# Row-0 transform moved ahead into the previous image's step (PSUM bank, copy and DMA placement), with the fold schedule spread over more steps

A Trainium2 kernel in raw Bass, reviewed for correctness before it was run.

## The reference

~~~python
import numpy as np
import jax
import jax.numpy as jnp
def _softmax(x, axis=-1):
    return jax.nn.softmax(x, axis=axis)
def _gelu(x):
    return jax.nn.gelu(x, approximate=True)
def _silu(x):
    return jax.nn.silu(x)
def _sigmoid(x):
    return jax.nn.sigmoid(x)
def _layernorm(x, axis=-1, eps=1e-5):
    m = jnp.mean(x, axis=axis, keepdims=True)
    v = jnp.var(x, axis=axis, keepdims=True)
    return (x - m) / jnp.sqrt(v + eps)
def _scatter_add(tgt, idx, src, axis=0):
    return tgt.at[idx].add(src)
def _segment_sum(src, seg, n):
    return jax.ops.segment_sum(src, seg, n)
kernel_name = 'mk_conv_seq_d1_conv_nhwc768_a81cee'
def setup_inputs(seed: int = 0):
    np.random.seed(seed)
    _w = jnp.asarray
    def _rec_inputs():
        import jax
        import jax.numpy as jnp
        _gk = jax.random.key(seed)
        x = -4.65e-05 + 0.9999 * jax.random.normal(jax.random.fold_in(_gk, 1), (4, 128, 128, 768), jnp.float32)
        return x
    x = _rec_inputs()
    def _L0_conv_setup():
        import jax, jax.numpy as jnp
        import numpy as np
        B, H, W, C = (4, 128, 128, 768)
        NUM_BLOCKS = 8
        BLOCK = C // NUM_BLOCKS
        HSF = 1
        SCALE = 0.02
        LAMBD = 0.01
        HARD_FRAC = 1.0
        def softshrink(v, lambd):
            return jnp.where(v > lambd, v - lambd, jnp.where(v < -lambd, v + lambd, 0.0))
        key = jax.random.key(seed)
        ks = jax.random.split(key, 5)
        return {'x': jax.random.normal(ks[0], (B, H, W, C), dtype=jnp.float32), 'w1': SCALE * jax.random.normal(ks[1], (2, NUM_BLOCKS, BLOCK, BLOCK * HSF), dtype=jnp.float32), 'b1': SCALE * jax.random.normal(ks[2], (2, NUM_BLOCKS, BLOCK * HSF), dtype=jnp.float32), 'w2': SCALE * jax.random.normal(ks[3], (2, NUM_BLOCKS, BLOCK * HSF, BLOCK), dtype=jnp.float32), 'b2': SCALE * jax.random.normal(ks[4], (2, NUM_BLOCKS, BLOCK), dtype=jnp.float32)}
    _L0_conv_all = _L0_conv_setup()
    _L0_conv_in = {k: v for k, v in _L0_conv_all.items() if k in ('w1', 'b1', 'w2', 'b2', )}
    del _L0_conv_all
    return {
        "x": x,
        "L0_conv_w1": _L0_conv_in["w1"],
        "L0_conv_b1": _L0_conv_in["b1"],
        "L0_conv_w2": _L0_conv_in["w2"],
        "L0_conv_b2": _L0_conv_in["b2"],
    }
def reference(x, L0_conv_w1, L0_conv_b1, L0_conv_w2, L0_conv_b2):
    import jax
    import jax.numpy as jnp
    def _L0_conv_ref(x, w1, b1, w2, b2):
        import jax, jax.numpy as jnp
        import numpy as np
        B, H, W, C = (4, 128, 128, 768)
        NUM_BLOCKS = 8
        BLOCK = C // NUM_BLOCKS
        HSF = 1
        SCALE = 0.02
        LAMBD = 0.01
        HARD_FRAC = 1.0
        def softshrink(v, lambd):
            return jnp.where(v > lambd, v - lambd, jnp.where(v < -lambd, v + lambd, 0.0))
        bias = x
        dtype = x.dtype
        xf = jnp.fft.rfft2(x.astype(jnp.float32), axes=(1, 2), norm='ortho')
        b, h, wf, c = xf.shape
        xf = xf.reshape(b, h, wf, NUM_BLOCKS, BLOCK)
        total_modes = H * W // 2 + 1
        kept = min(int(total_modes * HARD_FRAC), wf)
        xr = jnp.real(xf[:, :, :kept])
        xi = jnp.imag(xf[:, :, :kept])
        o1r = jax.nn.relu(jnp.einsum('bhwni,nio->bhwno', xr, w1[0]) - jnp.einsum('bhwni,nio->bhwno', xi, w1[1]) + b1[0])
        o1i = jax.nn.relu(jnp.einsum('bhwni,nio->bhwno', xi, w1[0]) + jnp.einsum('bhwni,nio->bhwno', xr, w1[1]) + b1[1])
        o2r = jnp.einsum('bhwno,noi->bhwni', o1r, w2[0]) - jnp.einsum('bhwno,noi->bhwni', o1i, w2[1]) + b2[0]
        o2i = jnp.einsum('bhwno,noi->bhwni', o1i, w2[0]) + jnp.einsum('bhwno,noi->bhwni', o1r, w2[1]) + b2[1]
        o2r = softshrink(o2r, LAMBD)
        o2i = softshrink(o2i, LAMBD)
        if kept < wf:
            pad = [(0, 0), (0, 0), (0, wf - kept), (0, 0), (0, 0)]
            o2r = jnp.pad(o2r, pad)
            o2i = jnp.pad(o2i, pad)
        xc = (o2r + 1j * o2i).reshape(b, h, wf, c)
        out = jnp.fft.irfft2(xc, s=(H, W), axes=(1, 2), norm='ortho').astype(dtype)
        return out + bias
    def _gn(v, G=32, eps=1e-5):
        B_, H_, W_, C_ = v.shape
        g = v.reshape(B_, H_, W_, G, C_ // G)
        m = jnp.mean(g, axis=(1, 2, 4), keepdims=True)
        s = jnp.var(g, axis=(1, 2, 4), keepdims=True)
        return ((g - m) / jnp.sqrt(s + eps)).reshape(v.shape)
    def _ln_c(v, eps=1e-6):
        m = jnp.mean(v, axis=-1, keepdims=True)
        s = jnp.var(v, axis=-1, keepdims=True)
        return (v - m) / jnp.sqrt(s + eps)
    def _ln_t(v, eps=1e-5):
        m = jnp.mean(v, axis=-1, keepdims=True)
        s = jnp.var(v, axis=-1, keepdims=True)
        return (v - m) / jnp.sqrt(s + eps)
    def _to_tokens(v):
        B_, H_, W_, C_ = v.shape
        return v.reshape(B_, H_ * W_, C_)
    def _from_tokens(t, like):
        return t.reshape(like.shape)
    x = _L0_conv_ref(x, L0_conv_w1, L0_conv_b1, L0_conv_w2, L0_conv_b2)
    return x
_drawn_inputs = setup_inputs
def setup_inputs(seed=0):
    import zlib
    import numpy as np
    out = dict(_drawn_inputs(seed))
    spreads = {}
    factors = {'L0_conv_b1': 8.0}
    for name, (base, spread) in spreads.items():
        noise = np.random.default_rng([zlib.crc32(name.encode()), seed]).standard_normal(out[name].shape)
        drawn = base * np.exp(spread * noise) if base else spread * noise
        out[name] = jnp.asarray(drawn.astype(out[name].dtype))
    for name, factor in factors.items():
        out[name] = (out[name] * factor).astype(out[name].dtype)
    return out
~~~

## The kernel before

This version passed the check below.

Parts that the change does not touch are left out, as marked.

~~~python
from contextlib import ExitStack
import concourse.bass as bass
from concourse import mybir
ACT = mybir.ActivationFunctionType
ALU = mybir.AluOpType
F32 = mybir.dt.float32
F32R = mybir.dt.float32r
B, H, W, C = 4, 128, 128, 768
NB = 8
CB = C // NB
LAMBD = 0.01
HC = H // 2 + 1
HS = H // 2 - 1
HALF = 64
KW = W // 2 + 1
PAIRS = 2
STEPS = B * NB // PAIRS
BIG = 128
SMALL = 2 * CB - BIG
CUT = BIG - CB
CG = 4
LINE_SIZES = [CG] * 22 + [2] * 4
LINE_GROUPS = [(sum(LINE_SIZES[:i]), n) for i, n in enumerate(LINE_SIZES)]
NG = len(LINE_GROUPS)
assert sum(LINE_SIZES) == CB and NG % 2 == 0
RING = 5
def packer_a(g):
    return "act" if g < RING + 2 or g % 3 == 2 else "dve"
def packer_h(g):
    if g < RING or g in (10, 16, 22):
        return "act"
    return "dve" if g % 2 else "pool"
def mover(g):
    return "dve" if g >= 4 and g % 2 else "act"
def upto(owner, g, who):
    return sum(owner(i) == who for i in range(g + 1))
PACKED_A = {who: upto(packer_a, NG - 1, who) for who in ("act", "dve")}
PACKED_H = {who: upto(packer_h, NG - 1, who) for who in ("act", "dve", "pool")}
MOVED = {who: upto(mover, NG - 1, who) for who in ("act", "dve")}
UNITS = [(g, g + 1) for g in range(0, NG, 2)]
NUNITS = len(UNITS)
UNIT_OF = {g: i for i, unit in enumerate(UNITS) for g in unit}
GROUP_PAIRS = ([[(6, 7), (8, 9), (10, 11), (12, 13)], [(0, 64), (14, 15), (16, 17), (18, 19)]]
               + [[(k + i, k + i + 1) for i in range(0, 8, 2)] for k in range(20, 60, 8)]
               + [[(60, 61), (62, 63)], [(2, 3), (4, 5)], [(1, None)]])
NU = len(GROUP_PAIRS)
EDGES = 1
PARTS = [(u, h) for u in range(NU) for h in range(-(-len(GROUP_PAIRS[u]) // 2))]
NP = len(PARTS)
LATE = 12
FOLD_ROWS = 10
FOLDS = -(-HALF // FOLD_ROWS)
FOLD_IN = {1: (0, 1, 2), 2: (3,), 3: (4,), 4: (5,), 5: (6,)}
HG = 5
NF = HC // HG
PLAIN = 4
HEAD = HG * PLAIN
TAIL = H - HEAD
FIRST_LINES = 20
STORE_AFTER = (1, 3, 5, 7, 9, 11, 12)
LOAD_ROWS = 16
PIECES = HALF // LOAD_ROWS
STORES = 2 * len(STORE_AFTER)
COLS = {}
_at = 0
for _name, _n in (("fwd_w", W), ("fwd_w_odd", W), ("fwd_h", H), ("inv_h", H), ("inv_w_even", W), ("inv_w_odd", W),
                  ("merge_even", H), ("merge_odd", H)):
    COLS[_name] = (_at, _at + _n)
    _at += _n
TABLE = _at
FWD = 2 * W
MIX = {}
# ... lines 73 to 77 left out
MIXED = _at
def transform_table():
# ... lines 80 to 89 left out
    kh = np.concatenate([np.arange(0, 65), -np.arange(1, 64)])
    fwd_w = np.zeros((128, 128))
    fwd_w[:, 0] = 1.0
    fwd_w[:, 1] = 1.0 - 2.0 * (n % 2)
    fwd_w[:, 2::2] = cos(n, kw)
    fwd_w[:, 3::2] = -sin(n, kw)
    fwd_w_odd = np.zeros((128, 128))
    fwd_w_odd[:, 0:2] = -fwd_w[:, 0:2]
    fwd_w_odd[:, 2::2] = fwd_w[:, 3::2]
    fwd_w_odd[:, 3::2] = -fwd_w[:, 2::2]
    half = np.arange(0, 65)
    fwd_h = np.zeros((128, 128))
# ... lines 102 to 144 left out
def build(nc, x, mix, table, out):
    with ExitStack() as ctx:
        def sb(name, shape, dt=F32):
            return ctx.enter_context(nc.sbuf_tensor(name, shape, dt))
        def sem(name):
            return ctx.enter_context(nc.semaphore(name))
# ... lines 151 to 187 left out
        ps = ctx.enter_context(nc.psum_tensor("ps", [128, 8, 512], F32))
# ... lines 189 to 231 left out
        tail_packed = sem("tail_packed")
        u_done = sem("u_done")
        v_done = sem("v_done")
        uv_ready = sem("uv_ready")
        y_plus = sem("y_plus")
# ... lines 237 to 244 left out
        line_sems = {"act": line_act, "dve": line_dve}
        def mat(name):
            a, b = COLS[name]
            return tab[:, a:b]
        def w1_parts(t):
            if t is w1lo:
                return tuple(t[:, a:a + BIG] for a in (MIX[n][0] for n in ("w1_small_small", "w1_big", "w1_small_big")))
            return t[:, 0:BIG], t[:, BIG:2 * BIG], t[:, 2 * BIG:3 * BIG]
        def w1_sources():
            a, b = MIX["w1_small_small"][0], MIX["w1_small_big"][0]
            return ((slice(a, a + 2 * BIG), slice(0, 2 * BIG)), (slice(b, b + BIG), slice(2 * BIG, 3 * BIG)))
        def mix_part(name):
            a, b = MIX[name]
            return wts[:, a:b]
        Z_BANK, BIG_BANK, SMALL_BANK, OUT_BANK = 0, 1, 3, 4
        E_BANK = OUT_BANK + 1
        ROW0_BANK = 4
        def line_bank(stage, g):
            return (g + ROW0_BANK + 1) % 8 if stage == 0 else g % 8
        def row_bank(g):
            return 2 * ((g + 1) % 4)
        def lines_before(q, stage, g):
            return 2 * NG * q + stage * NG + g
        def moved_count(q, g, who):
            return MOVED[who] * q + upto(mover, g, who)
        def wait_moved(engine, q, g):
            who = mover(g)
            engine.wait_ge(line_sems[who], moved_count(q, g, who))
        def batch_of(g):
            return next(i for i, last in enumerate(STORE_AFTER) if g <= last)
        def batch_part(g):
            return 2 if g == NF - 1 else 1
        def wait_batch(engine, q, g):
            engine.wait_ge(batch_ready[batch_of(g)], 2 * q + 4)
# ... lines 279 to 281 left out
        def line_moves(g):
            c, n = LINE_GROUPS[g]
            return (ydg[0:127, :, c:c + n],
                    ps[0:127, line_bank(0, g), 0:n * 128].rearrange("p (c k) -> p k c", c=n))
        def unit_parts(i):
            unit = UNITS[i]
            c, n = LINE_GROUPS[unit[0]]
            bank, m = line_bank(1, unit[0]), len(unit)
            d = ps[:, bank:bank + m, 0:n * 128]
            if n == CG:
                d = d.rearrange("p b (c k) -> p k (b c)", k=128)
            else:
                d = d.rearrange("p b (c k) -> p k b c", k=128)
            def taken(t):
                t = t[:, :, c:c + m * n]
                return t if n == CG else t.rearrange("p k (b c) -> p k b c", b=m)
            return taken, d[:, 0:HEAD], d[:, HEAD:H]
        def ucopy_of(g):
            a, b = odd_rows(g)
            return ydg[:, a:b, :] if g < PLAIN else ucopy[:, a - HEAD:b - HEAD, :]
        def fold_rows(i):
            return max(FOLD_ROWS * i, 1), min(FOLD_ROWS * i + FOLD_ROWS, HALF)
        def line_pack_moves(p, g):
            c, n = LINE_GROUPS[g]
            return ring[g % RING][:, 0:n, 0:127], xs[p][:, 1:128, c:c + n].rearrange("p h c -> p c h")
        def pack_moves(g, a=0, b=128):
            c, n = LINE_GROUPS[g]
# ... lines 309 to 336 left out
        def small_rows(u):
            return BIG if odds(u) else SMALL
        def odd_rows(g):
            return max(HG * g, 1), min(HG * g + HG, H // 2)
        def mirror(t, a, b):
            return t[:, H - a:H - b:-1, :]
        with nc.Block() as block:
            @block.sync
            def _(sp):
                sp.dma_start(tab[:, 0:FWD], table[:, 0:FWD]).then_inc(fwd_loaded, 16)
                def load_x(n, b, p):
                    src = x[bass.ds(b, 1), :, :, bass.ds(n * CB, CB)].rearrange("o h w c -> (o w) h c")
                    for i in range(PIECES):
                        a, e = i * LOAD_ROWS, (i + 1) * LOAD_ROWS
                        for lo, hi in ((a, e + (e == HALF)), (H + 1 - e, H + 1 - max(a, 1))):
                            sp.dma_start(xs[p][:, lo:hi, :], src[:, lo:hi, :]).then_inc(x_loaded[p][i], 16)
                def load_weights(n):
                    sp.dma_start(wts[:], mix[bass.ds(n, 1)].rearrange("o p c -> (o p) c")).then_inc(weights_loaded, 16)
# ... lines 355 to 358 left out
                def step(t, last):
                    for p in range(PAIRS):
                        q = t * PAIRS + p
                        if p == PAIRS - 1 and not last:
                            sp.wait_ge(shrunk, NP * q + NP)
                            load_weights((q + 1) // B)
# ... lines 365 to 367 left out
                        for g in STORE_AFTER:
                            e = HG * (g + 1)
                            wait_batch(sp, q, g)
                            sp.dma_start(dst[:, a:e, :], xs[p][:, a:e, :]).then_inc(stored[p], 16)
                            lo, hi = H - min(e, H // 2) + 1, H - max(a, 1) + 1
                            sp.dma_start(dst[:, lo:hi, :], xs[p][:, lo:hi, :]).then_inc(stored[p], 16)
                            a = e
                        sp.wait_ge(stored[p], (t + 1) * 16 * STORES)
                        if not last:
                            load_x((q + PAIRS) // B, (q + PAIRS) % B, p)
                with sp.Fori(0, STEPS - 1) as t:
                    step(t, False)
                step(STEPS - 1, True)
            @block.tensor
            def _(pe):
                def forward_lines(q, p):
                    pe.wait_ge(uv_ready, NF * q + NF - 3)
                    wait_batch(pe, q - 1, PLAIN - 1)
                    pe.wait_ge(pairs_folded, FOLDS * (q + 1))
                    pe.matmul(ps[:, ROW0_BANK, 0:CB], mat("fwd_w"), xs[p][:, 0, :],
                              start=True, stop=True).then_inc(row0_done, 1)
                    for g in range(NG):
                        bank = line_bank(0, g)
                        if g == 7:
                            pe.wait_ge(row0_copied, q + 1)
                        elif g > 7:
                            wait_moved(pe, q, g - 8)
                        elif g % 2:
                            pe.wait_ge(uv_ready, NF * q + NF - 3 + (g + 1) // 2)
                        who = packer_a(g)
                        pe.wait_ge(line_pack_sems[who], PACKED_A[who] * q + upto(packer_a, g, who))
                        for j in range(LINE_GROUPS[g][1]):
                            o = ps[:, bank, j * 128:(j + 1) * 128]
                            slot = ring[g % RING][:, j, :]
                            pe.matmul(o[0:HALF], slot[:, 0:HALF], mat("fwd_w"), start=True, stop=True)
                            mm = pe.matmul(o[HALF:127], slot[:, HALF:127], mat("fwd_w_odd"), start=True, stop=True)
                        mm.then_inc(line_done, 1)
                def inverse_lines(q):
                    for g in range(NG):
                        if g >= 8:
                            wait_unit(pe, q, g - 8)
                        who = packer_h(g)
                        pe.wait_ge(pack_sems[who], PACKED_H[who] * q + upto(packer_h, g, who))
                        if g < RING:
                            pe.wait_ge(tail_packed, RING * q + g + 1)
                        for j in range(LINE_GROUPS[g][1]):
                            mm = pe.matmul(ps[:, line_bank(1, g), j * 128:(j + 1) * 128], ring[g % RING][:, j, :],
                                           mat("inv_h"), start=True, stop=True)
                        mm.then_inc(line_done, 1)
                def lines_moved(q):
                    for who in ("act", "dve"):
                        pe.wait_ge(line_sems[who], moved_count(q, NG - 1, who))
                def fwd_big(q, u, h):
                    if u == EDGES and h == 0:
                        pe.wait_ge(edges_copied, q + 1)
                    if h == 0 and u in (1, 2):
                        pe.wait_ge(zbig_ready, NP * q + part_at(u - 1, 0))
                    elif h == 0 and u > 2:
                        pe.wait_ge(zsmall_ready, NU * q + u)
                    elif u > 1:
                        pe.wait_ge(zbig_ready, NP * q + part_at(u, 0))
                    pairs = part_pairs(u, h)
                    for k, kw in enumerate([a for a, _ in pairs] + [b for _, b in pairs if b is not None]):
                        t, s = spectrum(kw)
                        mm = pe.matmul(ps[:, z_bank(u, h), k * H:(k + 1) * H],
                                       t[:, s:s + 2, :].rearrange("p k c -> p (k c)")[:, 0:BIG], mat("fwd_h"),
                                       start=True, stop=True)
                    mm.then_inc(zbig_done, 1)
                def fwd_small(q, u):
                    if u > 1:
                        pe.wait_ge(zbig_ready, NP * q + last_part(u))
                    for k, pair in enumerate(GROUP_PAIRS[u]):
                        for i, kw in enumerate(pair):
                            if kw is not None:
                                t, s = spectrum(kw)
                                mm = pe.matmul(ps[i * SMALL:(i + 1) * SMALL, z_bank(u, "small"), k * H:(k + 1) * H],
                                               t[:, s + 1, CUT:CB], mat("fwd_h"), start=True, stop=True)
                    mm.then_inc(zsmall_done, 1)
                def mix1_whole(q, u):
# ... lines 447 to 451 left out
                    for i in range(halves(u)):
                        cols = slice(i * n, (i + 1) * n)
                        o = ps[:, BIG_BANK + i, 0:n]
                        pe.matmul(o, w1_parts(w1lo)[1], zhi[:, cols], start=True, stop=False)
                        pe.matmul(o, w1_parts(w1hi)[1], zhi[:, cols], start=False, stop=False)
# ... lines 457 to 502 left out
                def mix2_rows(q, u):
                    pe.wait_ge(hsmall_ready, NU * q + u + 1)
                    for h in range(-(-len(evens(u)) // 2)):
                        for o, pair, i, _ in mix2_outputs(u, h):
                            half = slice(i * SMALL, (i + 1) * SMALL)
                            mm = pe.matmul(o, hsmall[half, pair * H:(pair + 1) * H], mix_part("w2_small")[half],
                                           start=False, stop=True, skip_group_check=True)
                        mm.then_inc(mix2_done, 1)
                def merge(q):
                    pe.wait_ge(shrunk, NP * q + part_at(EDGES, 0))
                    pe.wait_ge(bias_done, NP * q + part_at(NU - 3, 0))
                    o = ps[:, E_BANK, 0:2 * CB].rearrange("p (k c) -> p k c", k=2)
                    pe.matmul(o, mat("merge_even"), edge[:, :, 0:CB], start=True, stop=False)
                    pe.matmul(o, mat("merge_odd"), edge[:, :, CB:2 * CB], start=False, stop=True).then_inc(merge_done, 1)
                def keep_warm(q, n):
                    pe.wait_ge(zsmall_ready, NU * q + NU)
                    for i in range(n):
                        pe.matmul(ps[:, Z_BANK, 0:H], mat("inv_h"), mat("fwd_h"), start=True, stop=True)
                def split_rows(o, hi, lo, a, b, cols):
                    yh, yl = yhi[:, a:b, cols], ylo[:, a - HEAD:b - HEAD, cols]
                    pe.matmul(o, lo, yh, start=True, stop=False)
                    pe.matmul(o, hi, yh, start=False, stop=False)
                    return pe.matmul(o, hi, yl, start=False, stop=True)
                def odd_part(q, g, cols):
                    a, b = odd_rows(g)
                    o = ps[:, row_bank(g) + 1, 0:(b - a) * CB].rearrange("p (h c) -> p h c", c=CB)[:, :, cols]
                    return split_rows(o, odd_hi[:], odd_lo[:], HC + a - 1, HC + b - 1, cols)
                def even_part(q, g, cols):
                    o = ps[:, row_bank(g), 0:HG * CB].rearrange("p (h c) -> p h c", c=CB)[:, :, cols]
                    a, b = HG * g, HG * g + HG
                    if g < PLAIN:
                        return pe.matmul(o, mat("inv_w_even"), ydg[:, a:b, cols], start=True, stop=True)
                    return split_rows(o, even_hi[:], even_lo[:], a, b, cols)
                def rows(q, g):
                    if g >= 4:
                        pe.wait_ge(uv_ready, NF * q + NF + g - 3)
                    odd_part(q, g, slice(0, CB)).then_inc(v_done, 1)
                    even_part(q, g, slice(0, CB)).then_inc(u_done, 1)
                def first_rows(q):
                    c = LINE_GROUPS[FIRST_LINES][0]
                    wait_unit(pe, q, FIRST_LINES - 1)
                    pe.wait_ge(inv_lo_ready, 1)
                    odd_part(q, 0, slice(0, c))
                    even_part(q, 0, slice(0, c))
                    wait_unit(pe, q, NG - 1)
                    odd_part(q, 0, slice(c, CB)).then_inc(v_done, 1)
                    even_part(q, 0, slice(c, CB)).then_inc(u_done, 1)
                pe.wait_ge(fwd_loaded, 16)
                pe.wait_ge(cleared, 1)
                with pe.Fori(0, STEPS) as t:
                    for p in range(PAIRS):
                        q = t * PAIRS + p
                        forward_lines(q, p)
                        pe.wait_ge(table_loaded, 16)
                        lines_moved(q)
                        pe.wait_ge(row0_moved, 32 * (q + 1))
                        for it in range(NU):
                            fwd_big(q, it, 0)
                            if it == 1 and p == 0:
                                pe.wait_ge(signs_set, t + 1)
                                pe.wait_ge(w1lo_ready, t + 1)
                            if it == 1:
                                fwd_big(q, it, 1)
                            if it >= 1:
                                mix1_whole(q, it - 1)
                            if it != 1 and (it, 1) in PARTS:
                                fwd_big(q, it, 1)
                            if it >= 2:
                                mix2_whole(q, it - 2)
                            fwd_small(q, it)
                            if it >= 1:
                                mix1_columns(q, it - 1)
                                mix1_rows(q, it - 1)
                            if it >= 2:
                                mix2_rows(q, it - 2)
                        mix2_whole(q, NU - 2)
                        mix2_rows(q, NU - 2)
                        mix1_whole(q, NU - 1)
                        mix1_columns(q, NU - 1)
                        mix1_rows(q, NU - 1)
                        merge(q)
                        mix2_whole(q, NU - 1)
                        mix2_rows(q, NU - 1)
                        keep_warm(q, 5)
                        inverse_lines(q)
                        first_rows(q)
                        for g in range(1, NF):
                            rows(q, g)
            @block.scalar
            def _(act):
                def pack_lines(q, p, g):
                    if g >= RING:
                        act.wait_ge(line_done, lines_before(q, 0, g - RING) + 1)
                    act.copy(*line_pack_moves(p, g)).then_inc(line_packed_act, 1)
                def pack(q, g):
                    act.wait_ge(line_done, lines_before(q, 1, g - RING) + 1)
                    act.copy(*pack_moves(g)).then_inc(packed_act, 1)
                def lines(q, p):
                    for g in range(NG):
                        if mover(g) == "act":
                            act.wait_ge(line_done, lines_before(q, 0, g) + 1)
                            act.copy(*line_moves(g)).then_inc(line_act, 1)
                        n = g + RING
                        if n < NG and packer_a(n) == "act":
                            pack_lines(q, p, n)
                def inverse_lines(q):
                    for g in range(NG):
                        n = g + RING
                        if n < NG and packer_h(n) == "act":
                            pack(q, n)
                        if g == UNITS[UNIT_OF[g]][-1]:
                            taken, head, tail = unit_parts(UNIT_OF[g])
                            act.wait_ge(line_done, lines_before(q, 1, g) + 1)
                            act.copy(taken(ydg[:, 0:HEAD, :]), head).then_inc(head_moved, 1)
                            act.copy(taken(yhi[:, HEAD:H, :]), tail).then_inc(hi_moved, 1)
                def move_row0(q):
                    act.wait_ge(row0_done, q + 1)
                    act.copy(row0[:], ps[:, ROW0_BANK, 0:CB]).then_inc(row0_copied, 1)
                    act.wait_ge(row0_copied, q + 1)
                    act.dma_start(ydg[127:128, :, :], row0[:]).then_inc(row0_moved, 16)
                    act.dma_start(yedge[127:128, 0:4:2, :],
                                  row0[0:2]).then_inc(row0_moved, 16)
                def early_pack(q, g):
                    act.wait_ge(shrunk, NP * q + last_part(NU - 3))
                    act.copy(*pack_moves(g, LATE, 128)).then_inc(packed_act, 1)
                def copy_big(q, u, h):
                    act.wait_ge(zbig_done, NP * q + part_at(u, h))
                    if u == 0 and h == 0:
                        act.wait_ge(y_plus, NF * q + NF)
                        wait_batch(act, q - 1, NF - 1)
                    if u >= 2:
                        act.wait_ge(big_mixed, NU * q + u - 1)
                    k, n, m = len(part_pairs(u, h)) * H, len(evens(u)) * H, halves(u)
                    dst = zbig[u % 2][:, 0:m * n].rearrange("p (i n) -> p i n", i=m)[:, :, 2 * h * H:2 * h * H + k]
                    act.copy(dst, ps[:, z_bank(u, h), 0:m * k].rearrange("p (i n) -> p i n", i=m)).then_inc(zbig_ready, 1)
                def round_big(q, u):
                    act.wait_ge(zbig_ready, NP * q + last_part(u))
# ... lines 640 to 643 left out
                def round_small(q, u):
# ... lines 645 to 648 left out
                    act.copy(zsmall_hi[u % 2][0:r, 0:n],
                             ps[0:r, z_bank(u, "small"), 0:n]).then_inc(zsmall_hi_ready, 1)
                def relu(q, u):
                    n, r, m = len(evens(u)) * H, small_rows(u), halves(u)
                    b1 = mix_part("b1")
                    act.wait_ge(big_mixed, NU * q + u + 1)
                    if u:
                        act.wait_ge(hbig_read, NU * q + u)
                    act.activation(hbig[:, 0:m * n].rearrange("p (i n) -> p i n", i=m),
                                   ps[:, BIG_BANK:BIG_BANK + m, 0:n], ACT.Relu, bias=b1[:, 0:1]).then_inc(hbig_ready, 1)
                    act.wait_ge(small_mixed, NU * q + u + 1)
                    if u:
                        act.wait_ge(mix2_done, NP * q + last_part(u - 1))
                    act.activation(hsmall[0:r, 0:n], ps[0:r, SMALL_BANK, 0:n], ACT.Relu,
                                   bias=b1[0:r, 1:2]).then_inc(hsmall_ready, 1)
                def step(t, last):
                    for p in range(PAIRS):
                        q = t * PAIRS + p
                        move_row0(q)
                        lines(q, p)
                        if p == 0:
                            act.wait_ge(weights_loaded, (t + 1) * 16)
                            a, b = MIX["w1_big"][0], MIX["w2_big"][1]
                            w = wts[CB:BIG, a:b].rearrange("p (i c) -> p i c", i=2)[:, :, 0:CB]
                            act.mul(w, w, -1.0)
                            a = MIX["w1_small_big"][0]
                            w = wts[:, a:a + 2 * BIG].rearrange("p (i c) -> p i c", i=2)[:, :, 0:CB]
                            act.mul(w, w, -1.0).then_inc(signs_set, 1)
                            act.wait_ge(signs_set, t + 1)
                            for w, to in w1_sources():
                                mm = act.copy(w1hi[:, to], wts[:, w])
                            mm.then_inc(w1hi_ready, 1)
                        for it in range(NU + 1):
                            if it < NU:
                                for h in range(2):
                                    if (it, h) in PARTS:
                                        copy_big(q, it, h)
                                round_big(q, it)
                                round_small(q, it)
                            if it == NU:
                                early_pack(q, 0)
                            if it >= 1:
                                relu(q, it - 1)
                        early_pack(q, 1)
                        act.wait_ge(merge_done, q + 1)
                        act.copy(ydg[:, 0:2, :].rearrange("p k c -> p (k c)"),
                                 ps[:, E_BANK, 0:2 * CB]).then_inc(merged, 1)
                        for g in range(2, RING):
                            early_pack(q, g)
                        act.wait_ge(merged, q + 1)
                        act.wait_ge(shrunk, NP * q + NP)
                        inverse_lines(q)
                        if not (last and p == PAIRS - 1):
                            act.wait_ge(pairs_folded, FOLDS * (q + 2))
                            act.wait_ge(line_done, lines_before(q + 1, 0, 0))
                            for g in range(RING):
                                pack_lines(q + 1, 1 - p, g)
                act.wait_ge(cleared, 1)
                act.wait_ge(pairs_folded, FOLDS)
                for g in range(RING):
                    pack_lines(0, 0, g)
                act.wait_ge(table_loaded, 16)
                act.copy(odd_hi[:], mat("inv_w_odd"))
                act.copy(even_hi[:], mat("inv_w_even")).then_inc(inv_hi_ready, 1)
                with act.Fori(0, STEPS - 1) as t:
                    step(t, False)
                step(STEPS - 1, True)
            @block.vector
            def _(dve):
                def fold(q, p, i):
                    a, b = fold_rows(i)
                    xp, xm = xs[p][:, a:b, :], mirror(xs[p], a, b)
                    if i == FOLDS - 1:
                        edges = xs[p][:, 0:HALF + 1:HALF, :]
                        dve.tensor_tensor(edges, edges, edges, ALU.add)
                    dve.tensor_tensor(xp, xp, xm, ALU.add).then_inc(pair_sums, 1)
                    dve.wait_ge(pair_sums, FOLDS * q + i + 1)
                    dve.scalar_tensor_tensor(xm, xm, -2.0, xp, ALU.mult, ALU.add).then_inc(pairs_folded, 1)
                def pack_lines(q, p, g):
                    dve.wait_ge(line_done, lines_before(q, 0, g - RING) + 1)
# ... lines 729 to 732 left out
                def lines(q, p):
                    for g in range(NG):
# ... lines 735 to 737 left out
                        n = g + RING
                        if n < NG and packer_a(n) == "dve":
                            pack_lines(q, p, n)
                def inverse_lines(q):
                    for g in range(NG):
                        n = g + RING
                        if n < NG and packer_h(n) == "dve":
                            pack(q, n)
                        if g == UNITS[UNIT_OF[g]][-1]:
# ... lines 747 to 768 left out
                def shrink(q, u, h):
# ... lines 770 to 780 left out
                    else:
                        wait_batch(dve, q - 1, NF - 1)
                    dve.tensor_tensor(parts(v), d, b2, ALU.add).then_inc(bias_done, 1)
                    dve.wait_ge(bias_done, NP * q + at)
# ... lines 785 to 794 left out
                def add_halves(q, p, g):
                    a, b = odd_rows(g)
                    xm = mirror(xs[p], a, b)
                    u, v = (ps[:, row_bank(g) + i, 0:HG * CB].rearrange("p (h c) -> p h c", c=CB) for i in (0, 1))
                    dve.wait_ge(v_done, NF * q + g + 1)
                    dve.scalar_tensor_tensor(xm, xm, 0.5, v[:, 0:b - a, :], ALU.mult, ALU.add)
                    dve.wait_ge(u_done, NF * q + g + 1)
                    lo = a - HG * g
                    for h in (0, HALF):
                        if HG * g <= h < HG * g + HG:
                            dve.scalar_tensor_tensor(xs[p][:, h, :], xs[p][:, h, :], 0.5, u[:, h - HG * g, :],
                                                     ALU.mult, ALU.add)
                    dve.scalar_tensor_tensor(ucopy_of(g), xs[p][:, a:b, :], 0.5, u[:, lo:lo + b - a, :],
                                             ALU.mult, ALU.add).then_inc(uv_ready, 1)
                def wait_loaded(p, times, i):
# ... lines 810 to 812 left out
                def fold_in(q, t, p, it):
                    for i in FOLD_IN[it]:
                        wait_loaded(1 - p, t + 1 + p, i)
                        fold(q + 1, 1 - p, i)
                def to_mixing(q, t, p):
                    lines(q, p)
                    copy_edges(q)
                    if p == 0:
                        split_weights(t)
                    remainder(q, 0)
                    remainder(q, 1)
                def step(t, last):
                    for p in range(PAIRS):
                        q = t * PAIRS + p
                        fold_next = not (last and p == PAIRS - 1)
                        if fold_next:
                            fold_in(q, t, p, 1)
                        for it in range(2, NU + 2):
                            if it < NU:
                                remainder(q, it)
                            for h in range(2):
                                if (it - 2, h) in PARTS:
                                    shrink(q, it - 2, h)
                            if it in FOLD_IN and fold_next:
                                fold_in(q, t, p, it)
                        dve.wait_ge(merged, q + 1)
                        dve.wait_ge(shrunk, NP * q + NP)
                        for g in range(RING):
                            dve.tensor_copy(*pack_moves(g, 0, LATE)).then_inc(tail_packed, 1)
                        inverse_lines(q)
                        for g in range(NF):
                            add_halves(q, p, g)
                        if fold_next:
                            to_mixing(q + 1, t + p, 1 - p)
                dve.memset(yedge[:], 0.0).then_inc(cleared, 1)
                dve.memset(clamped[0:1, 0:1], 0.0).then_inc(uv_ready, NF)
                dve.memset(clamped[0:1, 1:2], 0.0).then_inc(y_plus, NF)
                for i, ready in enumerate(batch_ready):
                    dve.memset(clamped[0:1, 2 + i:3 + i], 0.0).then_inc(ready, 2)
                dve.wait_ge(uv_ready, NF)
                dve.wait_ge(y_plus, NF)
                for ready in batch_ready:
                    dve.wait_ge(ready, 2)
                dve.wait_ge(cleared, 1)
                for i in range(FOLDS):
                    wait_loaded(0, 1, i)
                    fold(0, 0, i)
                to_mixing(0, 0, 0)
                dve.wait_ge(inv_hi_ready, 1)
                dve.tensor_tensor(odd_lo[:], mat("inv_w_odd"), odd_hi[:], ALU.subtract)
                dve.tensor_tensor(even_lo[:], mat("inv_w_even"), even_hi[:], ALU.subtract).then_inc(inv_lo_ready, 1)
                with dve.Fori(0, STEPS - 1) as t:
                    step(t, False)
                step(STEPS - 1, True)
            @block.gpsimd
            def _(pool):
# ... lines 869 to 873 left out
                def add(q, p, g):
                    a, b = odd_rows(g)
                    pool.wait_ge(uv_ready, NF * q + NF + g + 1)
                    pool.tensor_tensor(xs[p][:, a:b, :], ucopy_of(g), mirror(xs[p], a, b), ALU.add).then_inc(y_plus, 1)
                def subtract(q, p, g):
                    a, b = odd_rows(g)
                    xm = mirror(xs[p], a, b)
                    pool.wait_ge(y_plus, NF * q + NF + g + 1)
                    pool.tensor_tensor(xm, ucopy_of(g), xm, ALU.subtract).then_inc(batch_ready[batch_of(g)], batch_part(g))
                def step(t):
# ... lines 884 to 895 left out
def kernel(x, L0_conv_w1, L0_conv_b1, L0_conv_w2, L0_conv_b2):
# ... lines 897 to 903 left out
    args = [nc.dram_tensor(f"in_{name}", a.shape, mybir.dt.from_np(a.dtype), kind="ExternalInput").ap()
            for name, a in arrays.items()]
    out = nc.dram_tensor("out", (B, H, W, C), F32, kind="ExternalOutput").ap()
# ... lines 907 to 910 left out
~~~

## The change

The width transform of row 0 no longer opens each image's forward lines. The tensor engine now runs it for the next image just before the current image's inverse lines, using PSUM bank 2 while that bank is idle. The scalar engine copies the result out there, then sends it by DMA into `ydg` and `yedge` once the current image's row matmuls are done. This takes a matmul, copy and DMA chain off the start of every image after the first. Folding of the next image is spread more evenly over the mixing steps, and a final dummy increment feeds the extra transform in the last trip.

~~~diff
--- before.py
+++ after.py
@@ -49,9 +49,9 @@
 NP = len(PARTS)
 LATE = 12
 FOLD_ROWS = 10
 FOLDS = -(-HALF // FOLD_ROWS)
-FOLD_IN = {1: (0, 1, 2), 2: (3,), 3: (4,), 4: (5,), 5: (6,)}
+FOLD_IN = {1: (0, 1), 2: (2,), 3: (3,), 4: (4,), 5: (5,), 6: (6,)}
 HG = 5
 NF = HC // HG
 PLAIN = 4
 HEAD = HG * PLAIN
@@ -257,11 +257,12 @@
             a, b = MIX[name]
             return wts[:, a:b]
         Z_BANK, BIG_BANK, SMALL_BANK, OUT_BANK = 0, 1, 3, 4
         E_BANK = OUT_BANK + 1
-        ROW0_BANK = 4
+        ROW0_BANK = 2
+        FIRST_BANK = 5
         def line_bank(stage, g):
-            return (g + ROW0_BANK + 1) % 8 if stage == 0 else g % 8
+            return (g + FIRST_BANK) % 8 if stage == 0 else g % 8
         def row_bank(g):
             return 2 * ((g + 1) % 4)
         def lines_before(q, stage, g):
             return 2 * NG * q + stage * NG + g
@@ -382,18 +383,13 @@
             def _(pe):
                 def forward_lines(q, p):
                     pe.wait_ge(uv_ready, NF * q + NF - 3)
                     wait_batch(pe, q - 1, PLAIN - 1)
-                    pe.wait_ge(pairs_folded, FOLDS * (q + 1))
-                    pe.matmul(ps[:, ROW0_BANK, 0:CB], mat("fwd_w"), xs[p][:, 0, :],
-                              start=True, stop=True).then_inc(row0_done, 1)
                     for g in range(NG):
                         bank = line_bank(0, g)
-                        if g == 7:
-                            pe.wait_ge(row0_copied, q + 1)
-                        elif g > 7:
+                        if g > 7:
                             wait_moved(pe, q, g - 8)
-                        elif g % 2:
+                        elif g % 2 and g < 7:
                             pe.wait_ge(uv_ready, NF * q + NF - 3 + (g + 1) // 2)
                         who = packer_a(g)
                         pe.wait_ge(line_pack_sems[who], PACKED_A[who] * q + upto(packer_a, g, who))
                         for j in range(LINE_GROUPS[g][1]):
@@ -401,10 +397,16 @@
                             slot = ring[g % RING][:, j, :]
                             pe.matmul(o[0:HALF], slot[:, 0:HALF], mat("fwd_w"), start=True, stop=True)
                             mm = pe.matmul(o[HALF:127], slot[:, HALF:127], mat("fwd_w_odd"), start=True, stop=True)
                         mm.then_inc(line_done, 1)
+                def transform_row0(q, p):
+                    pe.wait_ge(pairs_folded, FOLDS * (q + 1))
+                    pe.matmul(ps[:, ROW0_BANK, 0:CB], mat("fwd_w"), xs[p][:, 0, :],
+                              start=True, stop=True).then_inc(row0_done, 1)
                 def inverse_lines(q):
                     for g in range(NG):
+                        if g == ROW0_BANK:
+                            pe.wait_ge(row0_copied, q + 2)
                         if g >= 8:
                             wait_unit(pe, q, g - 8)
                         who = packer_h(g)
                         pe.wait_ge(pack_sems[who], PACKED_H[who] * q + upto(packer_h, g, who))
@@ -548,8 +550,9 @@
                     odd_part(q, 0, slice(c, CB)).then_inc(v_done, 1)
                     even_part(q, 0, slice(c, CB)).then_inc(u_done, 1)
                 pe.wait_ge(fwd_loaded, 16)
                 pe.wait_ge(cleared, 1)
+                transform_row0(0, 0)
                 with pe.Fori(0, STEPS) as t:
                     for p in range(PAIRS):
                         q = t * PAIRS + p
                         forward_lines(q, p)
@@ -582,9 +585,10 @@
                         mix1_rows(q, NU - 1)
                         merge(q)
                         mix2_whole(q, NU - 1)
                         mix2_rows(q, NU - 1)
-                        keep_warm(q, 5)
+                        keep_warm(q, 4)
+                        transform_row0(q + 1, 1 - p)
                         inverse_lines(q)
                         first_rows(q)
                         for g in range(1, NF):
                             rows(q, g)
@@ -614,11 +618,12 @@
                             taken, head, tail = unit_parts(UNIT_OF[g])
                             act.wait_ge(line_done, lines_before(q, 1, g) + 1)
                             act.copy(taken(ydg[:, 0:HEAD, :]), head).then_inc(head_moved, 1)
                             act.copy(taken(yhi[:, HEAD:H, :]), tail).then_inc(hi_moved, 1)
-                def move_row0(q):
+                def copy_row0(q):
                     act.wait_ge(row0_done, q + 1)
                     act.copy(row0[:], ps[:, ROW0_BANK, 0:CB]).then_inc(row0_copied, 1)
+                def move_row0(q):
                     act.wait_ge(row0_copied, q + 1)
                     act.dma_start(ydg[127:128, :, :], row0[:]).then_inc(row0_moved, 16)
                     act.dma_start(yedge[127:128, 0:4:2, :],
                                   row0[0:2]).then_inc(row0_moved, 16)
@@ -663,9 +668,8 @@
                                    bias=b1[0:r, 1:2]).then_inc(hsmall_ready, 1)
                 def step(t, last):
                     for p in range(PAIRS):
                         q = t * PAIRS + p
-                        move_row0(q)
                         lines(q, p)
                         if p == 0:
                             act.wait_ge(weights_loaded, (t + 1) * 16)
                             a, b = MIX["w1_big"][0], MIX["w2_big"][1]
@@ -692,8 +696,10 @@
                         early_pack(q, 1)
                         act.wait_ge(merge_done, q + 1)
                         act.copy(ydg[:, 0:2, :].rearrange("p k c -> p (k c)"),
                                  ps[:, E_BANK, 0:2 * CB]).then_inc(merged, 1)
+                        act.wait_ge(row0_moved, 32 * (q + 1))
+                        copy_row0(q + 1)
                         for g in range(2, RING):
                             early_pack(q, g)
                         act.wait_ge(merged, q + 1)
                         act.wait_ge(shrunk, NP * q + NP)
@@ -702,12 +708,17 @@
                             act.wait_ge(pairs_folded, FOLDS * (q + 2))
                             act.wait_ge(line_done, lines_before(q + 1, 0, 0))
                             for g in range(RING):
                                 pack_lines(q + 1, 1 - p, g)
+                            act.wait_ge(v_done, NF * q + NF)
+                            act.wait_ge(u_done, NF * q + NF)
+                            move_row0(q + 1)
                 act.wait_ge(cleared, 1)
                 act.wait_ge(pairs_folded, FOLDS)
                 for g in range(RING):
                     pack_lines(0, 0, g)
+                copy_row0(0)
+                move_row0(0)
                 act.wait_ge(table_loaded, 16)
                 act.copy(odd_hi[:], mat("inv_w_odd"))
                 act.copy(even_hi[:], mat("inv_w_even")).then_inc(inv_hi_ready, 1)
                 with act.Fori(0, STEPS - 1) as t:
@@ -826,8 +837,10 @@
                         q = t * PAIRS + p
                         fold_next = not (last and p == PAIRS - 1)
                         if fold_next:
                             fold_in(q, t, p, 1)
+                        else:
+                            dve.memset(clamped[0:1, 0:1], 0.0).then_inc(pairs_folded, FOLDS)
                         for it in range(2, NU + 2):
                             if it < NU:
                                 remainder(q, it)
                             for h in range(2):
~~~

## The check

The check is the build for the chip, then a run in the instruction-level simulator with its race detector on. The run must end, and the outputs must be finite and agree with the reference within bounds. The ways it can end:

A. it passes
B. a data race: two accesses to the same memory (SBUF, PSUM or DRAM) that nothing orders, a PSUM bank conflict among them
C. a semaphore race: a wait that different increments can meet, or an increment or clear that is not ordered with a wait and can change what the wait sees
D. deadlock or hang: instructions wait on each other for ever, whether the build finds the cycle, the simulator stops, or the run times out
E. NaN or inf turns up in an output or on the way
F. wrong values: finite, but they differ from the reference by more than the check allows
G. a read of memory that was never written or still holds another tile's data, or an access out of bounds
H. the build refuses the kernel: no space, an operand or instruction that the hardware rules do not allow, or a check of the builder such as low-precision accumulation
I. the chip stops the program with an error

## The review, before the run

Constants: NF = 13, FOLDS = 7, NU = 10, NP = 17, 32 images (q = 0..31).

**Semaphore counts.**
- `row0_done` gets 1 before the loop and 1 per image, 33 in all. `copy_row0(q + 1)` waits for q + 2, at most 33. Safe.
- `row0_copied` also reaches 33, and the tensor engine waits `row0_copied, q + 2`. Safe.
- `pairs_folded` gets 7 + 31·7 = 224 from folds, plus 7 from the new `memset`, giving 231. `transform_row0(32, 0)` waits 7·33 = 231. Safe.
- `row0_moved` gains 32 per move. `act.wait_ge(row0_moved, 32 * (q + 1))` therefore holds the overwrite of `row0` until both DMAs of image q have read it.

**PSUM bank 2.**
- Before the transform it belongs to `BIG_BANK + 1`. Its last reader is a `relu`, and `mix2` has to wait for that result, so the read precedes the transform.
- After the transform, `if g == ROW0_BANK` guards the inverse line that takes bank 2.
- For image 0, forward line 5 uses bank (5+5)%8 = 2. It waits for the sixth scalar-engine pack, which follows `copy_row0(0)` and the `row0_copied` wait in that engine's order. Safe.

**Bank 4 at forward line 7.** The old wait is gone. Bank 4's last user is row group 9, and the opening wait `uv_ready >= NF*q + NF - 3` covers it. Lines 1, 3 and 5 keep their waits.

**Last trip.** `transform_row0(32, 0)` reads finished, finite row 0 of `xs[0]`. The stores only read it, and no load follows. The `clamped` memset comes after the previous image's `shrunk` wait. The next shrink has a `bias_done` wait that should order its write. Safe.

**Folds.** All seven indices still appear once. `xs[1-p]` depends on stores of image q−1 only, and DVE's folds stand behind mixing work of image q that the tensor engine issues before its new wait, so that wait closes no cycle. The scalar engine's `v_done`/`u_done` waits depend on DVE and tensor work that needs nothing later from the scalar engine.

**Least trusted: the destination of `move_row0(q + 1)`.** It writes `ydg[127:128, :, :]`, every row of partition 127. `ydg` has a second role: `ucopy_of(g)` returns `ydg[:, a:b, :]` when `g < PLAIN`. For groups 0–3 (rows 1..19) three parties touch it late in image q:
- The tensor engine reads it in `even_part`. The new `v_done` and `u_done` waits cover this.
- DVE writes it in `add_halves`. The tensor engine's `rows(q, 12)` waits `uv_ready >= NF*q + NF + 9`, so groups 0–8 are finished. Covered.
- GpSimd reads it in `add` and again in `subtract`, all partitions, including 127.

The third has no cover. GpSimd signals those reads only by `y_plus` and `batch_ready`. Image q's values of these are awaited by the stores, GpSimd itself, `forward_lines(q + 1)`, and image q+1's `copy_big` and `shrink`. None of these precedes the DMA in the scalar engine's order. `add_halves` and `rows` never wait for GpSimd. `pairs_folded` for q+1 was reached much earlier. `pack_lines(q + 1, ...)` for g < RING waits for no forward line.

The old code had the edge. `wait_batch(pe, q - 1, PLAIN - 1)` preceded the row-0 matmul, so `row0_done` carried GpSimd's completion to the scalar engine. That wait still guards the `line_moves` writes to partitions 0–126, but the DMA has moved in front of it.

The margin is also thin. Each group costs GpSimd two two-input operations of up to 480 elements, roughly 1 µs each at the Trainium skill's "GPSIMD Engine Reference" rate of about 2.6 cycles per element. Four groups take about 9 µs, close to the time DVE needs to reach group 8. The values may come out right in one run, but nothing orders the DMA write against the GpSimd reads. A `wait_batch(act, q, PLAIN - 1)` before `move_row0(q + 1)` would restore the edge.

**Shapes, dtypes, numerics.** The matmul, copy and DMAs are the same as before, only placed differently.

Chances: A 15%, B 76%, C 1%, D 2%, E 0.5%, F 4%, G 0.5%, H 0.5%, I 0.5%.

Forecast: B.

## The result

The version failed with a data race.

~~~text
RaceCondition: Single-core race (core 0)
WRITE(ydg) without proper synchronization with prior op READ(ydg) which is Pool instruction #24, but this WRITE is only synchronized with Pool instructions through #20. The current op is SDMA packets on HWDGE queue of Activation (qActDynamicHW) engines 0,1,2,3,4,5,6,7,8,9,10,11,12,13,14,15 (#2 on engine 0).
Prior Instruction I-6321 :  PL TensorTensor wait:S[y_plus]>=R[Pool_tmp_6316] out=[dt.float32@x0_set+11808:[[12288, 128], [-96, 5], [1, 96]]] in=[dt.float32@ydg_set+480:[[12288, 128], [1, 480]], dt.float32@x0_set+11808:[[12288, 128], [-96, 5], [1, 96]]] op=AluOpType.subtract  update:S[batch_ready0]++1
Current Instruction I-3434 : ACT DMACopy wait:S[row0_copied]>=R[Activation_tmp_3337] out=[dt.float32@ydg_set+1560576:[[12288, 1], [96, 128], [1, 96]]] in=[dt.float32@row0_set:[[96, 128], [1, 1], [1, 96]]] queue=qActDynamicHW mode=Copy oob_is_err=True cce_op=AluOpType.bypass single_packet=False ant_dge_precooked=False  update:S[row0_moved]+=16
~~~

## The repair

A later version passed the same check. Against the failing version:

~~~diff
--- before.py
+++ after.py
@@ -705,18 +705,19 @@
                         act.wait_ge(shrunk, NP * q + NP)
                         inverse_lines(q)
                         if not (last and p == PAIRS - 1):
                             act.wait_ge(pairs_folded, FOLDS * (q + 2))
                             act.wait_ge(line_done, lines_before(q + 1, 0, 0))
                             for g in range(RING):
                                 pack_lines(q + 1, 1 - p, g)
                             act.wait_ge(v_done, NF * q + NF)
                             act.wait_ge(u_done, NF * q + NF)
+                            wait_batch(act, q, PLAIN - 1)
                             move_row0(q + 1)
                 act.wait_ge(cleared, 1)
                 act.wait_ge(pairs_folded, FOLDS)
                 for g in range(RING):
                     pack_lines(0, 0, g)
                 copy_row0(0)
                 move_row0(0)
                 act.wait_ge(table_loaded, 16)
                 act.copy(odd_hi[:], mat("inv_w_odd"))
~~~

## Why

**The two accesses.** In the tool's message one row of `ydg` is 12288 elements per partition, that is 128 rows of 96. The write starts at element 1560576 = 127 · 12288 and spans `[96, 128], [1, 96]`. It is `act.dma_start(ydg[127:128, :, :], row0[:])` in `move_row0`, which writes every row of partition 127.

The read starts at element 480 = 5 · 96, covers 480 elements and all 128 partitions, and is a `subtract`. Since `ucopy_of(g)` returns `ydg[:, a:b, :]` when `g < PLAIN`, and `odd_rows(1)` is (5, 10), this is `subtract(q, p, 1)`. The increment agrees: `batch_of(1)` is 0, and the message shows `S[batch_ready0]++1`. The two accesses share partition 127, rows 5 to 9.

**Why nothing orders them.** In the lines shown, GpSimd announces that it has finished with `ydg` only through `y_plus` and `batch_ready`. Before the change, the row-0 matmul stood behind `wait_batch(pe, q - 1, PLAIN - 1)`. The edge ran on through `row0_done`, the copy and `row0_copied` to the DMA.

The change moves that matmul into `transform_row0(q + 1, 1 - p)`, ahead of image q's inverse lines. `row0_done` and `row0_copied` are then reached before image q's adds and subtracts, so they say nothing about them. The only wait shown on the DMA in the message is `S[row0_copied]`.

The new waits `act.wait_ge(v_done, NF * q + NF)` and `act.wait_ge(u_done, NF * q + NF)` bring in the tensor engine. Through `uv_ready` they also bring in DVE up to group 8. Neither `rows` nor `add_halves` waits for GpSimd after `ydg` has become its input. The earlier waits on `line_done` and `pairs_folded` are met before the subtracts as well. The checker could therefore credit the scalar engine's queue only with Pool instructions through #20, while the read is #24.

**The repair.** Its one line is `wait_batch(act, q, PLAIN - 1)`, placed before `move_row0(q + 1)`. `batch_of(3)` is 1, so it waits for `batch_ready[1]` to reach 2q + 4. The opening memset gives 2, and the subtracts of groups 2 and 3 give 1 each per image. After image q the count is 2 + 2(q + 1) = 2q + 4, so both subtracts of image q must have completed.

Groups 0 and 1 count in `batch_ready[0]`, which this line does not wait on. They are covered if GpSimd takes the groups in order. Its step is left out above, but the repaired version passed the detector, which supports that.

This is a cure. With the groups taken in order, the DMA is not issued until GpSimd has used partition 127 of rows 1 to 19, and nothing was done merely to quiet the checker. The `v_done` and `u_done` waits are kept, and the one-line repair leaves the fold schedule, the bank move and the last-trip memset as they were.

**Not settled.** The message names one pair. The reads in `add`, and those in groups 0, 2 and 3, have the same gap by the code, but no run shows them reported. What exactly Pool #20 is, and whether the values in this run would have come out right, is not shown.

## On a chip

It could do harm: the DMA may put the next image's row 0 into partition 127 before GpSimd has read it, which would spoil column w = 127 of the output in those of rows 1 to 19 and 109 to 127 whose read came too late. This rests on the code's indices and on the Trainium skill's "Trainium Architecture — The Big Picture", which calls unsynchronised access to the same memory a real hazard; no chip run is shown.

## The review in hindsight

The review named the fault, the letter and the line that repaired it. The deciding step was to list every role of the DMA's destination, not only its own: "`ydg` has a second role: `ucopy_of(g)` returns `ydg[:, a:b, :]` when `g < PLAIN`". It then took the three parties one at a time and found the third uncovered: "GpSimd signals those reads only by `y_plus` and `batch_ready`."

It also found where the lost edge had come from: "`wait_batch(pe, q - 1, PLAIN - 1)` preceded the row-0 matmul, so `row0_done` carried GpSimd's completion to the scalar engine." The message bears out the detail "all partitions, including 127", since the read's pattern is `[12288, 128]`.

Its estimate of the margin, about 9 µs for four groups, was not tested by the run.

## What to carry to other kernels

When an operation is moved earlier in a pipeline, list the waits that stood in front of it and ask which later accesses relied on them at second hand. Here a wait on the tensor engine had protected a DMA on another engine's queue through two semaphores. For each buffer the moved chain writes, find every alias and every engine that reads or writes it. Then check, for each access by another engine, that a wait that cannot be met until that access has completed stands before the moved write, directly or through other engines' waits.
